# A change to a kernel

A Trainium2 kernel in Tile for eight cores. Each change is traced through the code before it is run; then its result is given, and at the end why.

## The inputs

From the reference program:

~~~python
kernel_name = 'mk_sandwich_d1_jaxref_r2_a9e720'
_drawn_inputs = setup_float32
def setup_float32(seed: int=0):
    np.random.seed(seed)
    _w = jnp.asarray
    def _L0_attn_setup():
        import jax, jax.numpy as jnp
        import numpy as np
        H = 16
        W = 128
        NEG = -1000000000.0
        key = jax.random.key(0)
        k1, k2 = jax.random.split(key)
        x = jax.random.normal(k1, (4, 2048, 512), dtype=jnp.float32)
        w_qkv = jax.random.normal(k2, (512, 1536), dtype=jnp.float32) * 0.02
        return {'x': x, 'w_qkv': w_qkv}
    _L0_attn_in = _L0_attn_setup()
    def _L0_ffn_setup():
        import jax, jax.numpy as jnp
        import numpy as np
        B, S, H, F, E = (8, 1024, 512, 2048, 8)
        INIT_LAMBDA = 0.2
        key = jax.random.key(0)
        ks = jax.random.split(key, 12)
        std = 0.02
        return {'hidden_states': jax.random.normal(ks[0], (B, S, H), jnp.float32), 'gate_w1': jax.random.normal(ks[1], (H, H), jnp.float32) * 0.01, 'gate_b1': jnp.zeros((H,), jnp.float32), 'gate_w2': jax.random.normal(ks[2], (E, H), jnp.float32) * 0.01, 'gate_b2': jnp.full((E,), INIT_LAMBDA, jnp.float32), 'W1': jax.random.normal(ks[3], (F, H), jnp.float32) * std, 'b1': jax.random.normal(ks[4], (F,), jnp.float32) * std, 'W2': jax.random.normal(ks[5], (H, F), jnp.float32) * std, 'b2': jax.random.normal(ks[6], (H,), jnp.float32) * std, 'TW1': jax.random.normal(ks[7], (E, F, H), jnp.float32) * std, 'Tb1': jax.random.normal(ks[8], (E, F), jnp.float32) * std, 'TW2': jax.random.normal(ks[9], (E, H, F), jnp.float32) * std, 'Tb2': jax.random.normal(ks[10], (E, H), jnp.float32) * std}
    _L0_ffn_in = _L0_ffn_setup()
    _d = {'L0_attn_x': _L0_attn_in['x'], 'L0_attn_w_qkv': _L0_attn_in['w_qkv'], 'L0_ffn_gate_w1': _L0_ffn_in['gate_w1'], 'L0_ffn_gate_b1': _L0_ffn_in['gate_b1'], 'L0_ffn_gate_w2': _L0_ffn_in['gate_w2'], 'L0_ffn_gate_b2': _L0_ffn_in['gate_b2'], 'L0_ffn_W1': _L0_ffn_in['W1'], 'L0_ffn_b1': _L0_ffn_in['b1'], 'L0_ffn_W2': _L0_ffn_in['W2'], 'L0_ffn_b2': _L0_ffn_in['b2'], 'L0_ffn_TW1': _L0_ffn_in['TW1'], 'L0_ffn_Tb1': _L0_ffn_in['Tb1'], 'L0_ffn_TW2': _L0_ffn_in['TW2'], 'L0_ffn_Tb2': _L0_ffn_in['Tb2']}
    _x0 = _d['L0_attn_x']
    _d['L0_attn_x'] = jax.random.normal(jax.random.fold_in(jax.random.key(0), 1), (4, 2048, 512), dtype=_x0.dtype)
    del _x0
    return _d
def setup_float32(seed=0):
    import zlib
    import numpy as np
    out = dict(_drawn_inputs(seed))
    spreads = {'L0_ffn_gate_b1': (0.0, 0.737), 'L0_ffn_gate_b2': (0.20000000298023224, 0.2)}
    factors = {'L0_ffn_gate_w1': 3.548, 'L0_ffn_Tb1': 4.153, 'L0_ffn_Tb2': 2.72}
    for name, (base, spread) in spreads.items():
        noise = np.random.default_rng([zlib.crc32(name.encode()), seed]).standard_normal(out[name].shape)
        drawn = base * np.exp(spread * noise) if base else spread * noise
        out[name] = jnp.asarray(drawn.astype(out[name].dtype))
    for name, factor in factors.items():
        out[name] = (out[name] * factor).astype(out[name].dtype)
    return out
def setup_inputs():
    return {k: jnp.asarray(v).astype(jnp.bfloat16) for k, v in setup_float32(0).items()}
~~~

## The kernel

This version passes the check below. Lines that stand in the diff are not repeated here, as marked.

~~~python
from concourse import bass, mybir
from concourse.masks import make_identity
import concourse.tile as tile
BF = mybir.dt.bfloat16
F32 = mybir.dt.float32
ACT = mybir.ActivationFunctionType
ALU = mybir.AluOpType
AX = mybir.AxisListType
EPS = 1e-5
def input_shard_spec():
    c8 = ("core_a", "core_b", "hbm")
    return {
        "L0_attn_x": (("core_a", "core_b"), None, None),
        "L0_ffn_W1": (c8, None),
        "L0_ffn_W2": (None, c8),
        "L0_ffn_TW1": (None, c8, None),
        "L0_ffn_TW2": (None, None, c8),
    }
def kernel(tc, ins, outs):
    nc = tc.nc
    out = outs[0]
# ... lines 22 to 214 stand in the diff
                nc.vector.tensor_reduce(out=gc[:], in_=pg[:].rearrange("p (b t) -> p b t", t=2), axis=AX.X, op=ALU.add)
# ... lines 216 to 222 stand in the diff
                nc.vector.tensor_reduce(out=g8[:], in_=pg8[:].rearrange("p (b t) -> p b t", t=2), axis=AX.X, op=ALU.add)
                nc.vector.tensor_scalar(out=g8[:], in0=g8[:], scalar1=b2f[:], scalar2=None, op0=ALU.add)
                go = pp.tile([9, P], BF, name="go")
# ... lines 226 to 280 stand in the diff
~~~

## The check

Each version is built for the chip and then run in the instruction-level simulator with its race detector on. The run must end, and the outputs must be finite and agree with the reference within bounds. A version can fail by a data race, a semaphore race, a deadlock, NaN or inf, wrong values, a read of memory that it has not written, or a refusal by the build. The simulator fills memory that was never written with NaN and refuses most reads of bytes that still belong to an earlier tile. Tile gives a tile its slot at its first write; tiles of one tag take their slots in the order in which the code first writes them, while other ready work may be reordered; a deadlock over slots is found when the kernel is built.

## Change 1, to the kernel above

~~~diff
--- before.py
+++ after.py
@@ -22,193 +22,228 @@
     x = ins["L0_attn_x"]
     P = 128
     SC = 32 ** -0.5
-    stage = nc.dram_tensor("stage", [8, 8, 128, 512], BF)
+    PE, AC = mybir.EngineType.PE, mybir.EngineType.Activation
     from contextlib import ExitStack
     with ExitStack() as es:
         pp = es.enter_context(tc.tile_pool(name="persist", bufs=1))
+        big = es.enter_context(tc.tile_pool(name="big", bufs=2))
         psS = es.enter_context(tc.tile_pool(name="psS", bufs=2, space=bass.MemoryType.PSUM))
         psM = es.enter_context(tc.tile_pool(name="psM", bufs=2, space=bass.MemoryType.PSUM))
         psV = es.enter_context(tc.tile_pool(name="psV", bufs=2, space=bass.MemoryType.PSUM))
-        sm = es.enter_context(tc.tile_pool(name="small", bufs=4))
+        sm = es.enter_context(tc.tile_pool(name="small", bufs=6))
         wk = es.enter_context(tc.tile_pool(name="work", bufs=2))
+        W1r = pp.tile([P, 2, 8, 4, 128], BF, name="W1r")
+        W2r = pp.tile([P, 2, 8, 512], BF, name="W2r")
+        wq = W1r[:].rearrange("p a r k f -> p (a r k f)")[:, 0:6144].rearrange("p (k n) -> p k n", k=4)
+        gw1n = W2r[:, 0, 0:4, :]
         pid = nc.sync.partition_id()
         half = pid % 2
-        x1 = [pp.tile([P, 512], BF, name=f"x{j}") for j in range(9)]
-        wq = pp.tile([P, 4, 1536], BF, name="wq")
+        x1 = pp.tile([P, 9, 512], BF, name="x1")
+        wv = ins["L0_attn_w_qkv"][:, :].rearrange("(k p) n -> p k n", p=P)
+        for k in range(4):
+            nc.scalar.dma_start(out=wq[:, k, 0:1024], in_=wv[:, k, 0:1024])
         for j in range(9):
             off = (half * (15 - 2 * j) + j) * 128
-            nc.sync.dma_start(out=x1[j][:], in_=x[0, bass.ds(off, 128), :])
-            if j == 1:
-                wv = ins["L0_attn_w_qkv"][:, :].rearrange("(k p) n -> p k n", p=P)
-                for k in range(4):
-                    nc.scalar.dma_start(out=wq[:, k], in_=wv[:, k])
-        gw1n = pp.tile([P, 4, 512], BF, name="gw1n")
-        nc.scalar.dma_start(out=gw1n[:], in_=ins["L0_ffn_gate_w1"][:, :].rearrange("(k p) n -> p k n", p=P))
+            nc.sync.dma_start(out=x1[:, j], in_=x[0, bass.ds(off, 128), :])
+            if j == 2:
+                nc.sync.dma_start(out=wq[:, :, 1024:1536], in_=wv[:, :, 1024:1536])
+        nc.sync.dma_start(out=gw1n, in_=ins["L0_ffn_gate_w1"][:, :].rearrange("(k p) n -> p k n", p=P))
         w2n = pp.tile([8, 512], BF, name="w2n")
-        nc.scalar.dma_start(out=w2n[:], in_=ins["L0_ffn_gate_w2"][:, :])
+        nc.sync.dma_start(out=w2n[:], in_=ins["L0_ffn_gate_w2"][:, :])
         b2c = pp.tile([8, 1], BF, name="b2c")
-        nc.scalar.dma_start(out=b2c[:], in_=ins["L0_ffn_gate_b2"][:].rearrange("(p o) -> p o", o=1))
+        nc.sync.dma_start(out=b2c[:], in_=ins["L0_ffn_gate_b2"][:].rearrange("(p o) -> p o", o=1))
         bn = pp.tile([4, 128], BF, name="bn")
-        nc.scalar.dma_start(out=bn[:], in_=ins["L0_ffn_gate_b1"][:].rearrange("(a b) -> a b", b=128))
+        nc.sync.dma_start(out=bn[:], in_=ins["L0_ffn_gate_b1"][:].rearrange("(a b) -> a b", b=128))
         tb1 = pp.tile([9, 2048], BF, name="tb1")
-        nc.scalar.dma_start(out=tb1[0:8], in_=ins["L0_ffn_Tb1"][:, :])
-        nc.scalar.dma_start(out=tb1[8:9], in_=ins["L0_ffn_b1"][:].rearrange("(a b) -> a b", a=1))
+        nc.sync.dma_start(out=tb1[0:8], in_=ins["L0_ffn_Tb1"][:, :])
+        nc.sync.dma_start(out=tb1[8:9], in_=ins["L0_ffn_b1"][:].rearrange("(a b) -> a b", a=1))
         tb2 = pp.tile([9, 512], BF, name="tb2")
-        nc.scalar.dma_start(out=tb2[0:8], in_=ins["L0_ffn_Tb2"][:, :])
-        nc.scalar.dma_start(out=tb2[8:9], in_=ins["L0_ffn_b2"][:].rearrange("(a b) -> a b", a=1))
-        pTW = es.enter_context(tc.tile_pool(name="tw", bufs=1))
-        tw1 = pTW.tile([P, 16, 512], BF, name="tw1")
-        tw2 = pTW.tile([P, 32, 256], BF, name="tw2")
-        w1n = pTW.tile([P, 2, 512], BF, name="w1n")
-        w2m = pTW.tile([P, 4, 256], BF, name="w2m")
+        nc.sync.dma_start(out=tb2[0:8], in_=ins["L0_ffn_Tb2"][:, :])
+        nc.sync.dma_start(out=tb2[8:9], in_=ins["L0_ffn_b2"][:].rearrange("(a b) -> a b", a=1))
+        tw1 = big.tile([P, 16, 512], BF, tag="big", name="tw1")
+        tw2 = big.tile([P, 32, 256], BF, tag="big", name="tw2")
+        w1n = pp.tile([P, 2, 512], BF, name="w1n")
+        w2m = pp.tile([P, 4, 256], BF, name="w2m")
+        nc.sync.dma_start(out=w1n[:], in_=ins["L0_ffn_W1"][:, :].rearrange("(k p) n -> p k n", p=P))
+        nc.sync.dma_start(out=w2m[:], in_=ins["L0_ffn_W2"][:, :].rearrange("(k p) n -> p k n", p=P))
         for e in range(8):
             nc.sync.dma_start(out=tw1[16 * e:16 * e + 16], in_=ins["L0_ffn_TW1"][e].rearrange("(g f) h -> f g h", f=16))
         for e in range(8):
             nc.sync.dma_start(out=tw2[16 * e:16 * e + 16], in_=ins["L0_ffn_TW2"][e].rearrange("(g h) f -> h g f", h=16))
-        nc.sync.dma_start(out=w1n[:], in_=ins["L0_ffn_W1"][:, :].rearrange("(k p) n -> p k n", p=P))
-        nc.sync.dma_start(out=w2m[:], in_=ins["L0_ffn_W2"][:, :].rearrange("(k p) n -> p k n", p=P))
         ident = pp.tile([P, P], BF, name="ident")
         make_identity(nc, ident[:])
-        nhalf = pp.tile([P, 8], F32, name="nhalf")
+        nhalf = pp.tile([P, 1], F32, name="nhalf")
         nc.gpsimd.memset(nhalf[:], -0.5)
         gmask = pp.tile([P, 16], F32, name="gmask")
-        nc.vector.tensor_reduce(out=gmask[:], in_=ident[:].rearrange("p (e f) -> p f e", f=16), axis=AX.X, op=ALU.add)
         ex8 = pp.tile([8, 8, 16], BF, name="ex8")
-        nc.vector.tensor_copy(out=ex8[:], in_=ident[0:8, 0:8].unsqueeze(2).broadcast_to([8, 8, 16]))
         gw1T = pp.tile([P, 4, 512], BF, name="gw1T")
-        for k in range(4):
-            pt = psM.tile([P, 512], BF, tag="mm")
+        w2rep = pp.tile([P, 4, P], F32, name="w2rep")
+        gb1 = pp.tile([P, 4], F32, name="gb1")
+        b2rep = pp.tile([P, 1], F32, name="b2rep")
+        b2f = pp.tile([8, 1], F32, name="b2f")
+        xh2T = pp.tile([P, 4, 1024], BF, name="xh2T")
+        hp = pp.tile([P, 4, 4], F32, name="hp")
+        hs = pp.tile([P, 4], F32, name="hs")
+        hsall = pp.tile([P, 8, 4], F32, name="hsall")
+        ri = pp.tile([P, 8, 16], F32, name="ri")
+        idr = ident[:].unsqueeze(1).broadcast_to([P, 4, 128])
+        def mm_tile(shape, dt):
+            return psM.tile(shape, dt, tag="mm", name="mm")
+        def prep_T(k):
+            pt = mm_tile([P, 512], BF)
             for o in range(4):
                 nc.tensor.transpose(pt[:, o * 128:(o + 1) * 128], gw1n[:, o, k * 128:(k + 1) * 128], ident[:])
             nc.vector.tensor_copy(out=gw1T[:, k], in_=pt[:])
-        w2rep = pp.tile([P, 4, P], F32, name="w2rep")
-        pw = psM.tile([P, 4, 128], F32, tag="mm")
-        for ob in range(4):
-            nc.tensor.matmul(pw[:, ob], w2n[:, ob * 128:(ob + 1) * 128], ex8[:].rearrange("p a b -> p (a b)"), start=True, stop=True)
-        nc.vector.tensor_scalar_mul(out=w2rep[:], in0=pw[:], scalar1=1.0 / 2048)
-        pb = psM.tile([P, 4], BF, tag="mm")
-        nc.tensor.transpose(pb[:], bn[:], ident[0:4, 0:4])
-        gb1 = pp.tile([P, 4], F32, name="gb1")
-        nc.vector.tensor_copy(out=gb1[:], in_=pb[:])
-        pb2 = psM.tile([P, 1], F32, tag="mm")
-        nc.tensor.matmul(pb2[:], ex8[:].rearrange("p a b -> p (a b)"), b2c[:], start=True, stop=True)
-        b2rep = pp.tile([P, 1], F32, name="b2rep")
-        nc.vector.tensor_copy(out=b2rep[:], in_=pb2[:])
-        b2f = pp.tile([8, 1], F32, name="b2f")
-        nc.vector.tensor_copy(out=b2f[:], in_=b2c[:])
-        hs = pp.tile([P, 4], F32, name="hs")
-        hsall = pp.tile([P, 8, 4], F32, name="hsall")
-        W1r = [pp.tile([P, 8, 4, 128], BF, name=f"W1r{i}") for i in range(2)]
-        W2r = [pp.tile([P, 8, 512], BF, name=f"W2r{i}") for i in range(2)]
-        xh2T = pp.tile([P, 4, 1024], BF, name="xh2T")
+        def prep_misc():
+            nc.vector.tensor_reduce(out=gmask[:], in_=ident[:].rearrange("p (e f) -> p f e", f=16), axis=AX.X, op=ALU.add)
+            nc.vector.tensor_copy(out=ex8[:], in_=ident[0:8, 0:8].unsqueeze(2).broadcast_to([8, 8, 16]))
+            e8 = ex8[:].rearrange("p a b -> p (a b)")
+            pw = mm_tile([P, 4, 128], F32)
+            for ob in range(4):
+                nc.tensor.matmul(pw[:, ob], w2n[:, ob * 128:(ob + 1) * 128], e8, start=True, stop=True)
+            nc.vector.tensor_scalar_mul(out=w2rep[:], in0=pw[:], scalar1=1.0 / 2048)
+            pb = mm_tile([P, 4], BF)
+            nc.tensor.transpose(pb[:], bn[:], ident[0:4, 0:4])
+            nc.vector.tensor_copy(out=gb1[:], in_=pb[:])
+            pb2 = mm_tile([P, 1], F32)
+            nc.tensor.matmul(pb2[:], e8, b2c[:], start=True, stop=True)
+            nc.vector.tensor_copy(out=b2rep[:], in_=pb2[:])
+            nc.vector.tensor_copy(out=b2f[:], in_=b2c[:])
         def ln_stats(src):
-            st = sm.tile([P, 6], F32, tag="bnst")
+            st = sm.tile([P, 6], F32, tag="bnst", name="bnst")
             nc.vector.bn_stats(out=st[:], in_=src)
-            ag = sm.tile([P, 2], F32, tag="bnag")
+            ag = sm.tile([P, 2], F32, tag="bnag", name="bnag")
             nc.vector.bn_aggr(out=ag[:], in_=st[:])
-            ve = sm.tile([P, 1], F32, tag="ve")
+            ve = sm.tile([P, 1], F32, tag="ve", name="ve")
             nc.vector.tensor_scalar_add(out=ve[:], in0=ag[:, 1:2], scalar1=EPS)
-            rs = sm.tile([P, 1], F32, tag="rs")
+            rs = sm.tile([P, 1], F32, tag="rs", name="rs")
             nc.gpsimd.tensor_tensor(out=rs[:], in0=ve[:], in1=nhalf[:, 0:1], op=ALU.pow)
             return ag[:, 0:1], rs[:]
-        with tc.tile_pool(name="attn", bufs=1) as pa:
-            QT = [pa.tile([P, 1024], BF, name=f"QT{g}") for g in range(4)]
-            KT = [pa.tile([P, 1152], BF, name=f"KT{g}") for g in range(4)]
-            V = [pa.tile([P, 16, 33], BF, name=f"V{w}") for w in range(9)]
-            for w in range(9):
-                nc.gpsimd.memset(V[w][:, :, 32:33], 1.0)
-            PT = {}
-            def qkv_chunk(c):
-                xT = pa.tile([P, 4, 384], BF, tag="xT", bufs=2, name="xT")
-                for i in range(3):
-                    w = 3 * c + i
-                    m, rs = ln_stats(x1[w][:])
-                    xh = wk.tile([P, 512], BF, tag="xh")
-                    nc.vector.tensor_scalar(out=xh[:], in0=x1[w][:], scalar1=m, scalar2=rs, op0=ALU.subtract, op1=ALU.mult)
-                    pt = psM.tile([P, 4, 128], BF, tag="mm")
-                    for k in range(4):
-                        nc.tensor.transpose(pt[:, k], xh[:, k * 128:(k + 1) * 128], ident[:])
-                    nc.scalar.copy(out=xT[:, :, i * 128:(i + 1) * 128], in_=pt[:])
-                nq = 384 if c < 2 else 256
-                for g in range(4):
-                    for (dst, col, n) in ((QT, 0, nq), (KT, 512, 384)):
-                        ps = psM.tile([P, 512], F32, tag="mm")
-                        for k in range(4):
-                            nc.tensor.matmul(ps[:, :n], wq[:, k, col + g * 128:col + (g + 1) * 128], xT[:, k, :n], start=(k == 0), stop=(k == 3))
-                        nc.vector.tensor_copy(out=dst[g][:, c * 384:c * 384 + n], in_=ps[:, :n])
-                for i in range(3):
-                    w = 3 * c + i
-                    ps = psM.tile([P, 512], F32, tag="mm")
-                    for k in range(4):
-                        nc.tensor.matmul(ps[:], xT[:, k, i * 128:(i + 1) * 128], wq[:, k, 1024:1536], start=(k == 0), stop=(k == 3))
-                    nc.scalar.copy(out=V[w][:, :, 0:32], in_=ps[:].rearrange("p (h e) -> p h e", e=32))
-            def scores(w):
-                q0, q1 = max(w - 1, 0), min(w + 1, 7)
-                n = (q1 - q0 + 1) * 128
-                for p in range(8):
-                    ps = psS.tile([P, 2, 512], F32, tag="sc")
+        def ln_apply(dst, src, m, rs):
+            nc.vector.tensor_scalar(out=dst, in0=src, scalar1=m, scalar2=rs, op0=ALU.subtract, op1=ALU.mult)
+        with tc.tile_pool(name="attn", bufs=1) as pa, tc.manual_schedule(engines={PE, AC}):
+            QT = pa.tile([P, 4, 1024], BF, name="QT")
+            KT = pa.tile([P, 4, 1152], BF, name="KT")
+            V = pa.tile([P, 9, 16, 33], BF, name="V")
+            nc.gpsimd.memset(V[:, :, :, 32:33], 1.0)
+            xT = [pa.tile([P, 4, 384], BF, tag="xT", bufs=2, name="xT") for _ in range(2)]
+            xT = [xT[0], xT[1], pa.tile([P, 4, 384], BF, tag="xT", bufs=2, name="xT")]
+            xh = {}
+            blk = {}
+            def A(w):
+                m, rs = ln_stats(x1[:, w])
+                xh[w] = wk.tile([P, 512], BF, tag="xh", bufs=3, name="xh")
+                ln_apply(xh[w][:], x1[:, w], m, rs)
+            def T(w):
+                c, i = divmod(w, 3)
+                pt = mm_tile([P, 4, 128], BF)
+                for k in range(4):
+                    nc.tensor.transpose(pt[:, k], xh[w][:, k * 128:(k + 1) * 128], ident[:])
+                (nc.scalar.copy if c == 0 else nc.vector.tensor_copy)(out=xT[c][:, :, i * 128:(i + 1) * 128], in_=pt[:])
+            def QK(c, g, which):
+                dst, col = ((QT, 0), (KT, 512))[which]
+                n = 384 if (c < 2 or which) else 256
+                ps = mm_tile([P, 512], F32)
+                for k in range(4):
+                    nc.tensor.matmul(ps[:, :n], wq[:, k, col + g * 128:col + (g + 1) * 128], xT[c][:, k, :n], start=(k == 0), stop=(k == 3))
+                e = nc.scalar.copy if (c == 0 and which) else nc.vector.tensor_copy
+                e(out=dst[:, g, c * 384:c * 384 + n], in_=ps[:, :n])
+            def VV(w):
+                c, i = divmod(w, 3)
+                ps = mm_tile([P, 512], F32)
+                for k in range(4):
+                    nc.tensor.matmul(ps[:], xT[c][:, k, i * 128:(i + 1) * 128], wq[:, k, 1024:1536], start=(k == 0), stop=(k == 3))
+                nc.scalar.copy(out=V[:, w, :, 0:32], in_=ps[:].rearrange("p (h e) -> p h e", e=32))
+            def s_tile():
+                return psS.tile([P, 1024], F32, tag="sc", name="sc"), pa.tile([P, 1024], BF, tag="PT", bufs=22, name="PT")
+            def s_exp(ps, pt):
+                nc.scalar.activation(out=pt[:], in_=ps[:], func=ACT.Exp, scale=SC)
+            def S1(w, g):
+                q0 = max(w - 1, 0)
+                ps, pt = s_tile()
+                for r in range(4):
+                    nc.tensor.matmul(ps[:, r * 256:(r + 1) * 256], KT[r * 32:r * 32 + 32, g, w * 128:(w + 1) * 128], QT[r * 32:r * 32 + 32, g, q0 * 128:q0 * 128 + 256], start=True, stop=True)
                     for i in range(2):
-                        h = 2 * p + i
-                        g, r = h // 4, (h % 4) * 32
-                        nc.tensor.matmul(ps[:, i, :n], KT[g][r:r + 32, w * 128:(w + 1) * 128], QT[g][r:r + 32, q0 * 128:q0 * 128 + n], start=True, stop=True)
-                    pt = pa.tile([P, 2, 384], BF, tag="PT", bufs=28, name="PT")
-                    nc.scalar.activation(out=pt[:, :, :n], in_=ps[:, :, :n], func=ACT.Exp, scale=SC)
-                    PT[(w, p)] = (pt, q0)
-            def pv(n):
-                ks = [w for w in (n - 1, n, n + 1) if 0 <= w <= 8]
-                att = wk.tile([P, 512], BF, tag="att")
-                for hf in range(2):
-                    ps = psV.tile([P, 8, 33], F32, tag="pv")
-                    for hh in range(8):
-                        h = hf * 8 + hh
-                        for w in ks:
-                            pt, q0 = PT[(w, h // 2)]
-                            nc.tensor.matmul(ps[:, hh], pt[:, h % 2, (n - q0) * 128:(n - q0 + 1) * 128], V[w][:, h], start=(w == ks[0]), stop=(w == ks[-1]))
-                    ri = sm.tile([P, 8], F32, tag="ri")
-                    nc.vector.reciprocal(out=ri[:], in_=ps[:, :, 32])
-                    nc.vector.tensor_tensor(out=att[:, hf * 256:(hf + 1) * 256].rearrange("p (h e) -> p h e", e=32), in0=ps[:, :, 0:32], in1=ri[:].unsqueeze(2).broadcast_to([P, 8, 32]), op=ALU.mult)
-                m, rs = ln_stats(att[:])
-                y = wk.tile([P, 512], BF, tag="y")
-                nc.vector.tensor_scalar(out=y[:], in0=att[:], scalar1=m, scalar2=rs, op0=ALU.subtract, op1=ALU.mult)
-                nc.gpsimd.tensor_tensor(out=x1[n][:], in0=x1[n][:], in1=y[:], op=ALU.add)
-                m, rs = ln_stats(x1[n][:])
-                xh = wk.tile([P, 512], BF, tag="xh2")
-                nc.vector.tensor_scalar(out=xh[:], in0=x1[n][:], scalar1=m, scalar2=rs, op0=ALU.subtract, op1=ALU.mult)
-                pt = psM.tile([P, 4, 128], BF, tag="mm")
-                for k in range(4):
-                    nc.tensor.transpose(pt[:, k], xh[:, k * 128:(k + 1) * 128], ident[:])
+                        blk[(w, q0 + i, g * 4 + r)] = pt[:, r * 256 + i * 128:r * 256 + (i + 1) * 128]
+                s_exp(ps, pt)
+            def S2(w, n, gp):
+                ps, pt = s_tile()
+                for hh in range(8):
+                    g, r = gp * 2 + hh // 4, hh % 4
+                    nc.tensor.matmul(ps[:, hh * 128:(hh + 1) * 128], KT[r * 32:r * 32 + 32, g, w * 128:(w + 1) * 128], QT[r * 32:r * 32 + 32, g, n * 128:(n + 1) * 128], start=True, stop=True)
+                    blk[(w, n, gp * 8 + hh)] = pt[:, hh * 128:(hh + 1) * 128]
+                s_exp(ps, pt)
+            att = {}
+            xh2 = {}
+            def PV(n, hf):
+                ks = [w for w in (n - 1, n, n + 1) if w >= 0]
+                if hf == 0:
+                    att[n] = wk.tile([P, 512], BF, tag="att", name="att")
+                ps = psV.tile([P, 8, 33], F32, tag="pv", name="pv")
+                for hh in range(8):
+                    h = hf * 8 + hh
+                    for w in ks:
+                        nc.tensor.matmul(ps[:, hh], blk[(w, n, h)], V[:, w, h], start=(w == ks[0]), stop=(w == ks[-1]))
+                r = ri[:, n, hf * 8:hf * 8 + 8]
+                nc.vector.reciprocal(out=r, in_=ps[:, :, 32])
+                nc.vector.tensor_tensor(out=att[n][:, hf * 256:(hf + 1) * 256].rearrange("p (h e) -> p h e", e=32), in0=ps[:, :, 0:32], in1=r.unsqueeze(2).broadcast_to([P, 8, 32]), op=ALU.mult)
+                if hf == 1:
+                    m, rs = ln_stats(att[n][:])
+                    y = wk.tile([P, 512], BF, tag="y", name="y")
+                    ln_apply(y[:], att[n][:], m, rs)
+                    (nc.gpsimd if n < 6 else nc.vector).tensor_tensor(out=x1[:, n], in0=x1[:, n], in1=y[:], op=ALU.add)
+                    m, rs = ln_stats(x1[:, n])
+                    xh2[n] = wk.tile([P, 512], BF, tag="xh2", name="xh2")
+                    ln_apply(xh2[n][:], x1[:, n], m, rs)
+            def T3(n):
+                pt = mm_tile([P, 4, 128], BF)
+                for k in range(4):
+                    nc.tensor.transpose(pt[:, k], xh2[n][:, k * 128:(k + 1) * 128], ident[:])
                 nc.vector.tensor_copy(out=xh2T[:, :, n * 128:(n + 1) * 128], in_=pt[:])
-            hp = pp.tile([P, 4, 2], F32, name="hp")
-            def gate(c):
-                for o in range(4):
-                    ps = psM.tile([P, 512], F32, tag="mm")
-                    for k in range(4):
-                        nc.tensor.matmul(ps[:], gw1T[:, k, o * 128:(o + 1) * 128], xh2T[:, k, c * 512:(c + 1) * 512], start=(k == 0), stop=(k == 3))
-                    gj = wk.tile([P, 512], BF, tag="gj")
-                    nc.scalar.activation(out=gj[:], in_=ps[:], func=ACT.Relu, bias=gb1[:, o:o + 1], accum_out=hp[:, o, c:c + 1])
-            qkv_chunk(0)
-            scores(0)
-            scores(1)
-            pv(0)
-            qkv_chunk(1)
-            for w in (2, 3, 4):
-                scores(w)
-                pv(w - 1)
-            gate(0)
-            qkv_chunk(2)
-            for w in (5, 6, 7, 8):
-                scores(w)
-                pv(w - 1)
-            gate(1)
-            nc.vector.tensor_tensor(out=hs[:], in0=hp[:, :, 0], in1=hp[:, :, 1], op=ALU.add)
+            def G(c, o):
+                ps = mm_tile([P, 256], F32)
+                for k in range(4):
+                    nc.tensor.matmul(ps[:], gw1T[:, k, o * 128:(o + 1) * 128], xh2T[:, k, c * 256:(c + 1) * 256], start=(k == 0), stop=(k == 3))
+                gj = wk.tile([P, 256], BF, tag="gj", name="gj")
+                nc.scalar.activation(out=gj[:], in_=ps[:], func=ACT.Relu, bias=gb1[:, o:o + 1], accum_out=hp[:, o, c:c + 1])
+            env = dict(A=A, T=T, QK=QK, VV=VV, S1=S1, S2=S2, PV=PV, T3=T3, G=G, PT_=prep_T, PM=prep_misc)
+            def run(text):
+                for tok in text.split():
+                    name, *a = tok.split(":")
+                    if name == "QKb":
+                        c, g = map(int, a)
+                        QK(c, g, 0)
+                        QK(c, g, 1)
+                    else:
+                        env[name](*map(int, a))
+            run("""
+            A:0 T:0 A:1 T:1 A:2 T:2 QKb:0:0 S1:0:0 QKb:0:1 S1:0:1 S1:1:0 QKb:0:2 S1:0:2 S1:1:1 QKb:0:3 S1:0:3 A:3 VV:0
+            S1:1:2 VV:1 S1:1:3 A:4 VV:2 S2:1:2:0 T:3 S2:1:2:1 A:5 T:4 S1:2:0 T:5 QK:1:0:0 S1:2:1 QK:1:0:1 PV:0:0
+            S1:2:2 QKb:1:1 S1:2:3 PV:0:1 QKb:1:2 S2:2:3:0 QKb:1:3 S2:2:3:1 PV:1:0 S1:3:0 PV:1:1 S1:3:1 VV:3
+            S1:3:2 VV:4 A:6 S1:3:3 VV:5 T3:0 S2:3:4:0 A:7 PV:2:0 S2:3:4:1 PV:2:1 S1:4:0 A:8 T:6 T:7 PM S1:4:1 T:8 T3:1
+            S1:4:2 QKb:2:0 S1:4:3 QKb:2:1 S2:4:5:0 PT_:0 QKb:2:2 S2:4:5:1 PT_:1 QKb:2:3 S1:5:0 PV:3:0 S1:5:1 PV:3:1
+            S1:5:2 T3:2 VV:6 S1:5:3 VV:7 S2:5:6:0 VV:8 S2:5:6:1 PV:4:0 S1:6:0 PV:4:1 S1:6:1 T3:3 PT_:2 PT_:3 S1:6:2 G:0:0 G:0:1
+            S1:6:3 G:0:2 G:0:3 S2:6:7:0 PV:5:0 S2:6:7:1 PV:5:1 S1:7:0 T3:4 G:1:0 S1:7:1 G:1:1 S1:7:2 G:1:2 S1:7:3 G:1:3
+            S2:8:7:0 PV:6:0 S2:8:7:1 PV:6:1 T3:5 PV:7:0 PV:7:1 G:2:0 G:2:1 G:2:2 G:2:3 T3:6 T3:7 G:3:0 G:3:1 G:3:2 G:3:3
+            """)
+            nc.vector.tensor_reduce(out=hs[:], in_=hp[:], axis=AX.X, op=ALU.add)
         with tc.tile_pool(name="ffn", bufs=1) as pf:
-            S1 = [pf.tile([P, 8, 4, 128], BF, name=f"S1{i}") for i in range(2)]
-            S2 = [pf.tile([P, 8, 512], BF, name=f"S2{i}") for i in range(2)]
-            with tc.collective(replica_groups=[list(range(8))], shared_outs=[hsall[:], W1r[0][:], W1r[1][:], W2r[0][:], W2r[1][:], stage[:, :, :, :]], sems=13) as cc:
+            with tc.collective(replica_groups=[list(range(8))], shared_outs=[hsall[:], W1r[:], W2r[:]], sems=5) as cc:
                 s = cc.sems
                 inc = cc.remote_dma_broadcast_einops(hsall[:], hs[:], remote_sem=s[0], repeat="R p f -> S p R f")
                 cc.wait_inc(s[0], inc, acquire=[hsall[:]])
-                pg = psM.tile([P, 8], F32, tag="mm")
+                dmy = sm.tile([1, 8], F32, tag="dmy", name="dmy")
+                nc.scalar.activation(out=dmy[:], in_=hs[0:1, 0:1].broadcast_to([1, 8]), func=ACT.Gelu_apprx_tanh)
+                def m_base(ps, i, wt, fb, hb):
+                    lhs = w1n[:, fb, hb * 128:(hb + 1) * 128] if wt == 0 else w2m[:, hb, fb * 128:(fb + 1) * 128]
+                    nc.tensor.matmul(ps[:, i], lhs, idr, start=True, stop=False)
+                pend = []
+                for u in range(2):
+                    ps = psS.tile([P, 2, 4, 128], F32, tag="sc", name="mg")
+                    for i in range(2):
+                        m_base(ps, i, 0, 0, u * 2 + i)
+                    pend.append(ps)
+                pg = psM.tile([P, 8], F32, tag="mm", name="pg")
                 for ob in range(4):
                     nc.tensor.matmul(pg[:], w2rep[:, ob], hsall[:, :, ob], start=(ob == 0), stop=(ob == 3))
                 gc = pp.tile([P, 4], F32, name="gc")
@@ -216,7 +251,30 @@
                 nc.vector.tensor_scalar(out=gc[:], in0=gc[:], scalar1=b2rep[:], scalar2=None, op0=ALU.add)
                 G = pp.tile([P, 4, 16], BF, name="G")
                 nc.vector.tensor_tensor(out=G[:], in0=gmask[:].unsqueeze(1).broadcast_to([P, 4, 16]), in1=gc[:].unsqueeze(2).broadcast_to([P, 4, 16]), op=ALU.mult)
-                pg8 = psM.tile([8, 8], F32, tag="mm")
+                for wt in range(2):
+                    for fb in range(2):
+                        S = pf.tile([P, 4, 2, 4, 128], BF, tag="S", bufs=2, name="S")
+                        for u in range(2):
+                            if pend:
+                                ps = pend.pop(0)
+                            else:
+                                ps = psS.tile([P, 2, 4, 128], F32, tag="sc", name="mg")
+                                for i in range(2):
+                                    m_base(ps, i, wt, fb, u * 2 + i)
+                            for i in range(2):
+                                hb = u * 2 + i
+                                for q in range(8):
+                                    lhs = tw1[:, fb * 8 + q, hb * 128:(hb + 1) * 128] if wt == 0 else tw2[:, hb * 8 + q, fb * 128:(fb + 1) * 128]
+                                    nc.tensor.matmul(ps[:, i, :, q * 16:(q + 1) * 16], lhs, G[:], start=False, stop=(q == 7))
+                            for i in range(2):
+                                hb = u * 2 + i
+                                nc.scalar.copy(out=S[:, :, 0, hb], in_=ps[:, i])
+                                nc.vector.tensor_copy(out=S[:, :, 1, hb], in_=S[:, :, 0, hb])
+                        dst = (W1r[:, fb].rearrange("p r k f -> p r (k f)"), W2r[:, fb])[wt]
+                        sem = s[1 + wt * 2 + fb]
+                        inc = cc.remote_dma_broadcast_einops(dst, S[:].rearrange("p b t k f -> p (b t) (k f)"), remote_sem=sem, rearrange="R P S F -> S P R F")
+                        cc.wait_inc(sem, inc, acquire=[dst])
+                pg8 = psM.tile([8, 8], F32, tag="mm", name="pg8")
                 for ob in range(4):
                     nc.tensor.matmul(pg8[:], w2rep[:, ob].rearrange("p (e f) -> p f e", f=16)[:, 0], hsall[:, :, ob], start=(ob == 0), stop=(ob == 3))
                 g8 = pp.tile([8, 4], F32, name="g8")
@@ -226,55 +284,41 @@
                 nc.gpsimd.memset(go[:], 1.0)
                 vb = nc.vector.partition_id() // 2
                 nc.vector.tensor_copy(out=go[0:8, :], in_=g8[:, bass.ds(vb, 1)].broadcast_to([8, P]))
-                pmb = psM.tile([P, 16], F32, tag="mm")
+                pmb = psM.tile([P, 16], F32, tag="mm", name="pmb")
                 for fb in range(16):
                     nc.tensor.matmul(pmb[:, fb:fb + 1], tb1[:, fb * 128:(fb + 1) * 128], go[:, 0:1], start=True, stop=True)
                 mb1 = pp.tile([P, 16], F32, name="mb1")
                 nc.vector.tensor_copy(out=mb1[:], in_=pmb[:])
-                idr = ident[:].unsqueeze(1).broadcast_to([P, 4, 128])
-                def evict(ps, dst, k):
-                    d = dst.rearrange("p (b t) f -> p t b f", t=2)
-                    nc.vector.tensor_copy(out=d[:, 0], in_=ps[:])
-                    nc.scalar.copy(out=d[:, 1], in_=ps[:])
+            stage = pf.tile([P, 8, 8, 512], BF, name="stage")
+            with tc.collective(replica_groups=[list(range(8))], shared_outs=[stage[:]], sems=8) as cc, tc.manual_schedule(engines={PE}):
+                s = cc.sems
+                uT = [big.tile([P, 16, 512], BF, tag="big", name="uT") for _ in range(2)]
+                n1 = 0
                 for fb in range(2):
-                    for hb in range(4):
-                        ps = psS.tile([P, 4, 128], F32, tag="sc")
-                        nc.tensor.matmul(ps[:], w1n[:, fb, hb * 128:(hb + 1) * 128], idr, start=True, stop=False)
-                        for i in range(8):
-                            nc.tensor.matmul(ps[:, :, i * 16:(i + 1) * 16], tw1[:, fb * 8 + i, hb * 128:(hb + 1) * 128], G[:], start=False, stop=(i == 7))
-                        evict(ps, S1[fb][:, :, hb, :], hb)
-                    inc = cc.remote_dma_broadcast_einops(W1r[fb][:].rearrange("p r k f -> p r (k f)"), S1[fb][:].rearrange("p r k f -> p r (k f)"), remote_sem=s[1 + fb], rearrange="R P S F -> S P R F")
-                    cc.wait_inc(s[1 + fb], inc, acquire=[W1r[fb][:]])
-                for fb in range(2):
-                    for hb in range(4):
-                        ps = psS.tile([P, 4, 128], F32, tag="sc")
-                        nc.tensor.matmul(ps[:], w2m[:, hb, fb * 128:(fb + 1) * 128], idr, start=True, stop=False)
-                        for i in range(8):
-                            nc.tensor.matmul(ps[:, :, i * 16:(i + 1) * 16], tw2[:, hb * 8 + i, fb * 128:(fb + 1) * 128], G[:], start=False, stop=(i == 7))
-                        evict(ps, S2[fb][:, :, hb * 128:(hb + 1) * 128], hb)
-                    inc = cc.remote_dma_broadcast_einops(W2r[fb][:], S2[fb][:], remote_sem=s[3 + fb], rearrange="R P S F -> S P R F")
-                    cc.wait_inc(s[3 + fb], inc, acquire=[W2r[fb][:]])
-                for c in range(2):
-                    uT = pf.tile([P, 16, 512], BF, tag="uT", bufs=2, name="uT")
+                    for c in range(2):
+                        for R in range(8):
+                            if n1 % 2 == 0:
+                                ps = psS.tile([P, 512], F32, tag="sc", name="u")
+                            else:
+                                ps = psM.tile([P, 512], F32, tag="mm", name="u")
+                            n1 += 1
+                            for k in range(4):
+                                nc.tensor.matmul(ps[:], W1r[:, fb, R, k], xh2T[:, k, c * 512:(c + 1) * 512], start=(k == 0), stop=(k == 3))
+                            nc.scalar.activation(out=uT[c][:, fb * 8 + R], in_=ps[:], func=ACT.Gelu_apprx_tanh, bias=mb1[:, R * 2 + fb:R * 2 + fb + 1])
+                for j in range(8):
+                    c, t = divmod(j, 4)
+                    ps = psV.tile([P, 512], F32, tag="pv", name="o")
+                    nc.tensor.matmul(ps[:], go[:], tb2[:], start=True, stop=False)
                     for fb in range(2):
                         for R in range(8):
-                            ps = psS.tile([P, 512], F32, tag="sc")
-                            for k in range(4):
-                                nc.tensor.matmul(ps[:], W1r[fb][:, R, k], xh2T[:, k, c * 512:(c + 1) * 512], start=(k == 0), stop=(k == 3))
-                            nc.scalar.activation(out=uT[:, fb * 8 + R], in_=ps[:], func=ACT.Gelu_apprx_tanh, bias=mb1[:, R * 2 + fb:R * 2 + fb + 1])
-                    for t in range(4):
-                        j = c * 4 + t
-                        ps = psV.tile([P, 512], F32, tag="pv")
-                        nc.tensor.matmul(ps[:], go[:], tb2[:], start=True, stop=False)
-                        for fb in range(2):
-                            for R in range(8):
-                                nc.tensor.matmul(ps[:], uT[:, fb * 8 + R, t * 128:(t + 1) * 128], W2r[fb][:, R], start=False, stop=(fb == 1 and R == 7))
-                        m, rs = ln_stats(ps[:])
-                        y = wk.tile([P, 512], BF, tag="y")
-                        nc.vector.tensor_scalar(out=y[:], in0=ps[:], scalar1=m, scalar2=rs, op0=ALU.subtract, op1=ALU.mult)
-                        ot = pf.tile([P, 512], BF, tag="ot", bufs=4, name="ot")
-                        nc.vector.tensor_tensor(out=ot[:], in0=x1[j][:], in1=y[:], op=ALU.add)
-                        inc = cc.remote_dma_broadcast_einops(stage[j], ot[:], remote_sem=s[5 + j], repeat="R p f -> S R p f")
-                        cc.wait_inc(s[5 + j], inc, acquire=[stage[j]])
-                        nc.sync.dma_start(out=out[:, j * 128:(j + 1) * 128, :], in_=stage[j].rearrange("(b t) p f -> t b p f", t=2)[0])
-                        nc.sync.dma_start(out=out[:, (15 - j) * 128:(16 - j) * 128, :], in_=stage[j].rearrange("(b t) p f -> t b p f", t=2)[1])
+                            nc.tensor.matmul(ps[:], uT[c][:, fb * 8 + R, t * 128:(t + 1) * 128], W2r[:, fb, R], start=False, stop=(fb == 1 and R == 7))
+                    m, rs = ln_stats(ps[:])
+                    y = wk.tile([P, 512], BF, tag="y", name="y")
+                    ln_apply(y[:], ps[:], m, rs)
+                    ot = wk.tile([P, 512], BF, tag="xh", bufs=3, name="ot")
+                    nc.vector.tensor_tensor(out=ot[:], in0=x1[:, j], in1=y[:], op=ALU.add)
+                    inc = cc.remote_dma_broadcast_einops(stage[:, j], ot[:], remote_sem=s[j], repeat="R p f -> S p R f")
+                    cc.wait_inc(s[j], inc, acquire=[stage[:, j]])
+                    for t2 in range(2):
+                        jj = 15 - j if t2 else j
+                        nc.sync.dma_start(out=out[:, jj * 128:(jj + 1) * 128, :].rearrange("b p f -> p b f"), in_=stage[:, j].rearrange("p (b t) f -> p t b f", t=2)[:, t2])
~~~

### Trace

1. The diff in order.
- Setup: `stage` leaves DRAM; pool `big` (bufs=2) is added; `small` goes to 6; `wq` becomes a view of `W1r`, `gw1n` a view of `W2r`; x1 becomes one tile.
- Loads: most move from `nc.scalar` to `nc.sync`; `wq` is loaded in five pieces; tw1/tw2 take tag `big`.
- Prep: moved into `prep_T` and `prep_misc`, called later; `nhalf` becomes [P,1].
- Attention: rewritten as tokens under `manual_schedule(engines={PE, AC})`; the score tile becomes [P,1024] with `S1` and `S2`; PT has 22 slots; the gate runs in four chunks of 256.
- Collective 1: 5 semaphores, combined S tiles, two early base tiles in `pend`.
- Collective 2: 8 semaphores, `stage` in SBUF, uT in tag `big`, PE in code order.

2. Do the aliased views hold? W1r has 2·8·4·128 = 8192 elements per partition; the view takes 6144 = 4·1536. W2r[:, 0, 0:4] is 4·512, the shape of `gw1n`. Could a peer's broadcast land in W1r while `wq` is still read here? A peer's S needs its `G`, hence `hsall`, hence this core's `hs`. That `hs` reduces all of `hp`, whose inputs come through QK, VV and PV, so every `wq` read is behind it. `gw1n` is read by `prep_T`, whose gw1T feeds every gate matmul. The chain `hs` → `s[0]` → `G` closes this.

3. Is there space? Persist is about 67 KiB, `big` 32, work about 10. Attention adds QT 8, KT 9, V 9.3, xT 6 and PT 44, about 76, for roughly 186 in all. The FFN pool takes S 16 and stage 64, 80 in all, in place of attention. The Trainium skill's SBUF page gives about 208 KiB usable, so the margin is well above 5. PSUM: psS 2·4 KiB is four banks, psM two, psV two, eight in all.

4. Does each token find its inputs? First trips: T:0 follows A:0; QKb:0:0 follows T:2; S1:0:0 reads KT columns 0-127 and QT 0-255 of g=0. PV:0:0 reads (0,0,h) and (1,0,h), h=0..7, from S1:0:0, 0:1, 1:0 and 1:1, all earlier; V0 and V1 are there. Middle: PV:3:0 needs (2,3) from S2:2:3:0, (3,3) from S1:3, (4,3) from S1:4, and V2 to V4, all placed earlier. Last: PV:7 needs S2:6:7, S1:7, S2:8:7 and V6 to V8. G:0:0 comes after T3:0, T3:1, PT_:0 to 3 and PM; G:3 follows T3:6 and T3:7. `blk` has every key.

5. Can slots deadlock under the fixed PE and ACT order? PT: 16 tiles precede PV:1:0, which frees S1:0:0, 0:1, 1:0 and 1:1; PV:1:1 frees four more. At tile 23 (S1:4:0), PV:2 has freed six further, so fourteen of 22 are back. The 34th tile comes after PV:3, with about 14 live. xh2 has two slots: PV:3:1 needs T3:1 done, PV:4:1 needs T3:2, PV:7:1 needs T3:5; each stands earlier in the text. xT[2] at T:6 needs xT[0], last read by VV:2. mm, pv and sc tiles are evicted inside their token. Code order is itself a valid execution, so no cycle appears.

6. Which banks do the score matmuls write? Before: `ps[:, i, :n]` of [P, 2, 512] gave head i a bank of its own, and a tile held two row positions in two banks. Now `ps[:, r * 256:(r + 1) * 256]` with operands at `KT[r * 32:r * 32 + 32, ...]`. In fp32, 256 columns are 1 KiB: r=0 takes bytes 0-1023, r=1 takes 1024-2047, both in the tile's first bank; r=2 and r=3 share the second. The output covers partitions 0-127, so all quadrants are common. K=32 at starts 0, 32, 64 and 96 makes four distinct row tiles.

7. Does anything order r=0 against r=1? They are consecutive on TensorE with no wait between them, and `manual_schedule` only fixes their queue order. The Trainium skill's TensorE page says matmuls in different row groups run concurrently, starting about 4 ns apart. Its PSUM page says different row tiles may not access one bank at the same time, that software must synchronise them, and that such writes raise the collision error or give wrong sums. Tile's bank tracking gives two TensorE instructions queue order only. So the pair in S1:0:0 is an unordered bank conflict.

8. Does S2 repeat it? In S2:1:2:0, hh=0..3 write columns 0-511, one bank, with r=0,1,2,3: four row tiles in one bank. hh=4..7 do the same in the second. Every S1 and S2 token, down to S2:8:7:1, has this form. The `start=True` flags do no further harm, since no score group accumulates.

9. Collective 1: `pend` holds both sc slots, each i a full bank. `m_base` starts the bank; eight q matmuls add 64 columns each with K=128, so row tiles do not differ there. ScalarE writes S[:, :, 0, hb] and VectorE copies it from SBUF. The pop order u=0, u=1 for wt=0, fb=0 matches the bases built. Semaphores run s[0], then 1+2·wt+fb = 1..4, and 5 are declared. `dmy` reads `hs`, which is written.

10. Collective 2: uT[0] and uT[1] take the slots of tw1 and tw2 once their reads end. `stage[:, j]` is [P,8,512], matching "S p R f" with R=8; s[0..7] are one per j. The output view is [P,4,512] on both sides; jj=0 and 15 at j=0, 7 and 8 at j=7, so all sixteen blocks are written. `ot` takes one of three xh slots. No fault is found here.

11. Weighing: aliasing, token order, slots, space and the collectives hold. The score matmuls do not: from S1:0:0 on, adjacent TensorE instructions of different row tiles write one bank with nothing but queue order. It is met in the first score token on every schedule. What remains uncertain is whether the race detector models row-tile concurrency; without that, the values come out right and the version would pass. The forecast is a data race reported as a PSUM bank conflict in the attention scores.

Verdict before the run: it fails with a data race (chance of passing: 35 in 100).

### Result

The version failed with a data race.

~~~text
concourse.bass_interp.WorkerRaceCondition: Worker process crashed during simulation: 1 (exit code 1), 2 (exit code 1), 3 (exit code 1), 4 (exit code 1), 5 (exit code 1), 6 (exit code 1), 7 (exit code 1), 8 (exit code 1)
Worker 1 raised bass_rust.PsumBankConflict: PSUM bank conflict (core 0): PE WRITE(sc_260) and the earlier PE WRITE(sc_260) both use PSUM bank 0, partitions 0-31, and nothing orders them: the earlier instruction is PE instruction #42 and engine PE is only synchronized with PE instructions through #40. PSUM collision: two Tensor Engine matmuls from different row tiles (stationary operands at SBUF partitions 0 and 32, tiling mode 32x128) write the same PSUM bank quadrant (partitions 0-127 and 0-127) without ordering. The PE array runs different row tiles of one tiling mode concurrently; on trn2 t [cut]
Prior Instruction I-262 :  PE Matmult wait:S[DVE_88]>=28 out=[dt.float32@sc_260_set:[[1024, 128], [1, 256]]] in=[dt.bfloat16@QT_193_set:[[4096, 32], [1, 256]], dt.bfloat16@KT_194_set:[[4608, 32], [1, 128]]] start_tensor_calc=True stop_tensor_calc=True tile_size=(32, 128) tile_position=(0, 0) ldweights=False  layer=timed_kernel
Current Instruction I-263 :  PE Matmult out=[dt.float32@sc_260_set+256:[[1024, 128], [1, 256]]] in=[dt.bfloat16@QT_193_set+131072:[[4096, 32], [1, 256]], dt.bfloat16@KT_194_set+147456:[[4608, 32], [1, 128]]] start_tensor_calc=True stop_tensor_calc=True tile_size=(32, 128) tile_position=(32, 0) ldweights=False  layer=timed_kernel
Prior Instruction Traceback:
File "kernel.py", line 219, in kernel
run("""
File "kernel.py", line 218, in run
env[name](*map(int, a))
File "kernel.py", line 165, in S1
nc.tensor.matmul(ps[:, r * 256:(r + 1) * 256], KT[r * 32:r * 32 + 32, g, w * 128:(w + 1) * 128], QT[r * 32:r * 32 + 32, g, q0 * 128:q0 * 128 + 256]
~~~

## Trying a fix

Steps 6 to 8 found it. I-262 and I-263 are r=0 and r=1 of an `S1` tile: tile_position (0, 0) and (32, 0), offsets 0 and 256 of sc_260, bank 0. The message is cut. Each bank of `S1` and `S2` must hold one row tile.

~~~diff
--- before.py
+++ after.py
@@ -159,18 +159,19 @@
             def s_exp(ps, pt):
                 nc.scalar.activation(out=pt[:], in_=ps[:], func=ACT.Exp, scale=SC)
-            def S1(w, g):
+            def S1(w, gr):
                 q0 = max(w - 1, 0)
                 ps, pt = s_tile()
-                for r in range(4):
-                    nc.tensor.matmul(ps[:, r * 256:(r + 1) * 256], KT[r * 32:r * 32 + 32, g, w * 128:(w + 1) * 128], QT[r * 32:r * 32 + 32, g, q0 * 128:q0 * 128 + 256], start=True, stop=True)
+                for u in range(4):
+                    g, r = gr // 2 * 2 + u % 2, gr % 2 * 2 + u // 2
+                    nc.tensor.matmul(ps[:, u * 256:(u + 1) * 256], KT[r * 32:r * 32 + 32, g, w * 128:(w + 1) * 128], QT[r * 32:r * 32 + 32, g, q0 * 128:q0 * 128 + 256], start=True, stop=True)
                     for i in range(2):
-                        blk[(w, q0 + i, g * 4 + r)] = pt[:, r * 256 + i * 128:r * 256 + (i + 1) * 128]
+                        blk[(w, q0 + i, g * 4 + r)] = pt[:, u * 256 + i * 128:u * 256 + (i + 1) * 128]
                 s_exp(ps, pt)
-            def S2(w, n, gp):
+            def S2(w, n, rp):
                 ps, pt = s_tile()
                 for hh in range(8):
-                    g, r = gp * 2 + hh // 4, hh % 4
+                    g, r = hh % 4, rp * 2 + hh // 4
                     nc.tensor.matmul(ps[:, hh * 128:(hh + 1) * 128], KT[r * 32:r * 32 + 32, g, w * 128:(w + 1) * 128], QT[r * 32:r * 32 + 32, g, n * 128:(n + 1) * 128], start=True, stop=True)
-                    blk[(w, n, gp * 8 + hh)] = pt[:, hh * 128:(hh + 1) * 128]
+                    blk[(w, n, g * 4 + r)] = pt[:, hh * 128:(hh + 1) * 128]
                 s_exp(ps, pt)
             att = {}
@@ -218,7 +219,7 @@
                         env[name](*map(int, a))
             run("""
-            A:0 T:0 A:1 T:1 A:2 T:2 QKb:0:0 S1:0:0 QKb:0:1 S1:0:1 S1:1:0 QKb:0:2 S1:0:2 S1:1:1 QKb:0:3 S1:0:3 A:3 VV:0
+            A:0 T:0 A:1 T:1 A:2 T:2 QKb:0:0 QKb:0:1 S1:0:0 S1:0:1 S1:1:0 QKb:0:2 S1:1:1 QKb:0:3 S1:0:2 S1:0:3 A:3 VV:0
             S1:1:2 VV:1 S1:1:3 A:4 VV:2 S2:1:2:0 T:3 S2:1:2:1 A:5 T:4 S1:2:0 T:5 QK:1:0:0 S1:2:1 QK:1:0:1 PV:0:0
-            S1:2:2 QKb:1:1 S1:2:3 PV:0:1 QKb:1:2 S2:2:3:0 QKb:1:3 S2:2:3:1 PV:1:0 S1:3:0 PV:1:1 S1:3:1 VV:3
+            S1:2:2 QKb:1:1 S1:2:3 PV:0:1 QKb:1:2 QKb:1:3 S2:2:3:0 S2:2:3:1 PV:1:0 S1:3:0 PV:1:1 S1:3:1 VV:3
             S1:3:2 VV:4 A:6 S1:3:3 VV:5 T3:0 S2:3:4:0 A:7 PV:2:0 S2:3:4:1 PV:2:1 S1:4:0 A:8 T:6 T:7 PM S1:4:1 T:8 T3:1
             S1:4:2 QKb:2:0 S1:4:3 QKb:2:1 S2:4:5:0 PT_:0 QKb:2:2 S2:4:5:1 PT_:1 QKb:2:3 S1:5:0 PV:3:0 S1:5:1 PV:3:1
~~~

Each bank now gets one row tile: two groups of 256 columns in `S1`, four of 128 in `S2`. Reuse of a slot waits for the exp. The moved tokens put every QT and KT group before its first score. The new risk is the 22 PT slots: `S2` tiles now live until PV:n:1, yet tile 23 still finds fourteen freed. Later faults in the aliased weights or in the collectives may have been hidden, which lowers the chance. Chance of passing: 75 in 100.

The patched version passed the check.

The pass confirms that one row tile per bank removes the conflict, that the moved tokens find their inputs and that 22 PT slots suffice; the patched version was not run on a chip. It cures the fault. It gives up the first score between `QKb:0:0` and `QKb:0:1`. "Each bank of `S1` and `S2` must hold one row tile" is too strict: a wait between the writes would also do. No other printed place needs mending.

## Why change 1 failed

The deciding rule is the PSUM page's: different row tiles may not write one bank at the same time, and software must order them. Before the change, `ps[:, i, :n]` of [P, 2, 512] gave each of a tile's two row tiles its own bank, and the slot's next tile waited for the exp.

The chip has the same hazard: the PSUM page measured error 1004 at four or more fp32 columns per matmul (not run).

The trace in hindsight. The forecast was right. Steps 6 and 7 decided it and hold, and step 8 extends them to `S2`, which the failing run did not reach. Recounted: 16 PT tiles before PV:1:0, 14 freed by the 23rd, the 34th after PV:3, and four PSUM banks for `psS`. Step 11 left open whether the detector models concurrent row tiles; the message settles that it does. The patched version's pass agrees with steps 2 to 5, 9 and 10.

To carry over. When score tiles are repacked so that several K=32 matmuls of one tiling mode share a PSUM tile, compute each output's bank from its byte offset and check that each 32-partition quadrant of a bank receives only one row tile unless a wait or an explicit drain separates the writes.
